# Sharing the first-block weight low-half splits between the Vector engine and GpSimd in a DLRM tower kernel

A Trainium2 kernel in raw Bass, reviewed for correctness before it was run.

## The reference

~~~python
import numpy as np
import jax
import jax.numpy as jnp
def _softmax(x, axis=-1):
    return jax.nn.softmax(x, axis=axis)
def _gelu(x):
    return jax.nn.gelu(x, approximate=True)
def _silu(x):
    return jax.nn.silu(x)
def _sigmoid(x):
    return jax.nn.sigmoid(x)
def _layernorm(x, axis=-1, eps=1e-05):
    m = jnp.mean(x, axis=axis, keepdims=True)
    v = jnp.var(x, axis=axis, keepdims=True)
    return (x - m) / jnp.sqrt(v + eps)
def _scatter_add(tgt, idx, src, axis=0):
    return tgt.at[idx].add(src)
def _segment_sum(src, seg, n):
    return jax.ops.segment_sum(src, seg, n)
kernel_name = 'mk_dlrm_tower_d1_rec_r8_758a94'
def setup_inputs(seed: int=0):
    np.random.seed(seed)
    _w = jnp.asarray
    def _rec_inputs():
        import jax
        import jax.numpy as jnp
        _tk = jax.random.key(seed)
        dense_ctx = jax.random.normal(jax.random.fold_in(_tk, 190), (2048, 16), jnp.float32)
        ids = jnp.stack([jax.random.randint(jax.random.fold_in(_tk, 200 + f), (2048,), 0, v, jnp.int32) for f, v in enumerate([1000, 1250, 1000, 12500, 12500, 1000, 1000, 1000, 12500, 12500, 1000, 125000, 1250, 125000, 1000, 1250, 1250, 1250, 125000, 12500, 1000, 12500, 1250, 1000, 1000, 12500, 1000, 1000, 1000, 12500, 1000, 1000, 1000, 1000, 1000, 1000, 1000, 1250, 1250, 1000])], axis=1)
        tbl_0 = 0.05 * jax.random.normal(jax.random.fold_in(_tk, 500 + 0), (1000, 64), jnp.float32)
        tbl_1 = 0.05 * jax.random.normal(jax.random.fold_in(_tk, 500 + 1), (1250, 64), jnp.float32)
        tbl_2 = 0.05 * jax.random.normal(jax.random.fold_in(_tk, 500 + 2), (1000, 64), jnp.float32)
        tbl_3 = 0.05 * jax.random.normal(jax.random.fold_in(_tk, 500 + 3), (12500, 64), jnp.float32)
        tbl_4 = 0.05 * jax.random.normal(jax.random.fold_in(_tk, 500 + 4), (12500, 64), jnp.float32)
        tbl_5 = 0.05 * jax.random.normal(jax.random.fold_in(_tk, 500 + 5), (1000, 64), jnp.float32)
        tbl_6 = 0.05 * jax.random.normal(jax.random.fold_in(_tk, 500 + 6), (1000, 64), jnp.float32)
        tbl_7 = 0.05 * jax.random.normal(jax.random.fold_in(_tk, 500 + 7), (1000, 64), jnp.float32)
        tbl_8 = 0.05 * jax.random.normal(jax.random.fold_in(_tk, 500 + 8), (12500, 64), jnp.float32)
        tbl_9 = 0.05 * jax.random.normal(jax.random.fold_in(_tk, 500 + 9), (12500, 64), jnp.float32)
        tbl_10 = 0.05 * jax.random.normal(jax.random.fold_in(_tk, 500 + 10), (1000, 64), jnp.float32)
        tbl_11 = 0.05 * jax.random.normal(jax.random.fold_in(_tk, 500 + 11), (125000, 64), jnp.float32)
        tbl_12 = 0.05 * jax.random.normal(jax.random.fold_in(_tk, 500 + 12), (1250, 64), jnp.float32)
        tbl_13 = 0.05 * jax.random.normal(jax.random.fold_in(_tk, 500 + 13), (125000, 64), jnp.float32)
        tbl_14 = 0.05 * jax.random.normal(jax.random.fold_in(_tk, 500 + 14), (1000, 64), jnp.float32)
        tbl_15 = 0.05 * jax.random.normal(jax.random.fold_in(_tk, 500 + 15), (1250, 64), jnp.float32)
        tbl_16 = 0.05 * jax.random.normal(jax.random.fold_in(_tk, 500 + 16), (1250, 64), jnp.float32)
        tbl_17 = 0.05 * jax.random.normal(jax.random.fold_in(_tk, 500 + 17), (1250, 64), jnp.float32)
        tbl_18 = 0.05 * jax.random.normal(jax.random.fold_in(_tk, 500 + 18), (125000, 64), jnp.float32)
        tbl_19 = 0.05 * jax.random.normal(jax.random.fold_in(_tk, 500 + 19), (12500, 64), jnp.float32)
        tbl_20 = 0.05 * jax.random.normal(jax.random.fold_in(_tk, 500 + 20), (1000, 64), jnp.float32)
        tbl_21 = 0.05 * jax.random.normal(jax.random.fold_in(_tk, 500 + 21), (12500, 64), jnp.float32)
        tbl_22 = 0.05 * jax.random.normal(jax.random.fold_in(_tk, 500 + 22), (1250, 64), jnp.float32)
        tbl_23 = 0.05 * jax.random.normal(jax.random.fold_in(_tk, 500 + 23), (1000, 64), jnp.float32)
        tbl_24 = 0.05 * jax.random.normal(jax.random.fold_in(_tk, 500 + 24), (1000, 64), jnp.float32)
        tbl_25 = 0.05 * jax.random.normal(jax.random.fold_in(_tk, 500 + 25), (12500, 64), jnp.float32)
        tbl_26 = 0.05 * jax.random.normal(jax.random.fold_in(_tk, 500 + 26), (1000, 64), jnp.float32)
        tbl_27 = 0.05 * jax.random.normal(jax.random.fold_in(_tk, 500 + 27), (1000, 64), jnp.float32)
        tbl_28 = 0.05 * jax.random.normal(jax.random.fold_in(_tk, 500 + 28), (1000, 64), jnp.float32)
        tbl_29 = 0.05 * jax.random.normal(jax.random.fold_in(_tk, 500 + 29), (12500, 64), jnp.float32)
        tbl_30 = 0.05 * jax.random.normal(jax.random.fold_in(_tk, 500 + 30), (1000, 64), jnp.float32)
        tbl_31 = 0.05 * jax.random.normal(jax.random.fold_in(_tk, 500 + 31), (1000, 64), jnp.float32)
        tbl_32 = 0.05 * jax.random.normal(jax.random.fold_in(_tk, 500 + 32), (1000, 64), jnp.float32)
        tbl_33 = 0.05 * jax.random.normal(jax.random.fold_in(_tk, 500 + 33), (1000, 64), jnp.float32)
        tbl_34 = 0.05 * jax.random.normal(jax.random.fold_in(_tk, 500 + 34), (1000, 64), jnp.float32)
        tbl_35 = 0.05 * jax.random.normal(jax.random.fold_in(_tk, 500 + 35), (1000, 64), jnp.float32)
        tbl_36 = 0.05 * jax.random.normal(jax.random.fold_in(_tk, 500 + 36), (1000, 64), jnp.float32)
        tbl_37 = 0.05 * jax.random.normal(jax.random.fold_in(_tk, 500 + 37), (1250, 64), jnp.float32)
        tbl_38 = 0.05 * jax.random.normal(jax.random.fold_in(_tk, 500 + 38), (1250, 64), jnp.float32)
        tbl_39 = 0.05 * jax.random.normal(jax.random.fold_in(_tk, 500 + 39), (1000, 64), jnp.float32)
        _rk = jax.random.fold_in(_tk, 7)
        W_top1 = 0.0354441 * jax.random.normal(jax.random.fold_in(_tk, 801), (796, 512), jnp.float32)
        W_top2 = 0.0441942 * jax.random.normal(jax.random.fold_in(_tk, 802), (512, 256), jnp.float32)
        W_top3 = 0.0625 * jax.random.normal(jax.random.fold_in(_tk, 803), (256, 1), jnp.float32)
        b_top1 = jnp.zeros((512,), jnp.float32)
        b_top2 = jnp.zeros((256,), jnp.float32)
        return (dense_ctx, ids, tbl_0, tbl_1, tbl_2, tbl_3, tbl_4, tbl_5, tbl_6, tbl_7, tbl_8, tbl_9, tbl_10, tbl_11, tbl_12, tbl_13, tbl_14, tbl_15, tbl_16, tbl_17, tbl_18, tbl_19, tbl_20, tbl_21, tbl_22, tbl_23, tbl_24, tbl_25, tbl_26, tbl_27, tbl_28, tbl_29, tbl_30, tbl_31, tbl_32, tbl_33, tbl_34, tbl_35, tbl_36, tbl_37, tbl_38, tbl_39, W_top1, b_top1, W_top2, b_top2, W_top3)
    dense_ctx, ids, tbl_0, tbl_1, tbl_2, tbl_3, tbl_4, tbl_5, tbl_6, tbl_7, tbl_8, tbl_9, tbl_10, tbl_11, tbl_12, tbl_13, tbl_14, tbl_15, tbl_16, tbl_17, tbl_18, tbl_19, tbl_20, tbl_21, tbl_22, tbl_23, tbl_24, tbl_25, tbl_26, tbl_27, tbl_28, tbl_29, tbl_30, tbl_31, tbl_32, tbl_33, tbl_34, tbl_35, tbl_36, tbl_37, tbl_38, tbl_39, W_top1, b_top1, W_top2, b_top2, W_top3 = _rec_inputs()
    def _L0_rec_setup():
        import jax, jax.numpy as jnp
        import numpy as np
        def _pair_indices(num_fields):
            i_idx, j_idx = np.triu_indices(num_fields, k=1)
            return (jnp.asarray(i_idx), jnp.asarray(j_idx))
        key = jax.random.key(seed)
        k1, k2 = jax.random.split(key)
        B, F, D = (256, 40, 64)
        P = F * (F - 1) // 2
        x = jax.random.normal(k1, (B, F, D), dtype=jnp.float32)
        W = jax.random.normal(k2, (P, D, D), dtype=jnp.float32) * (1.0 / np.sqrt(D))
        return {'x': x, 'W': W}
    _L0_rec_all = _L0_rec_setup()
    _L0_rec_in = {k: v for k, v in _L0_rec_all.items() if k in ('W',)}
    del _L0_rec_all
    return {'dense_ctx': dense_ctx, 'ids': ids, 'tbl_0': tbl_0, 'tbl_1': tbl_1, 'tbl_2': tbl_2, 'tbl_3': tbl_3, 'tbl_4': tbl_4, 'tbl_5': tbl_5, 'tbl_6': tbl_6, 'tbl_7': tbl_7, 'tbl_8': tbl_8, 'tbl_9': tbl_9, 'tbl_10': tbl_10, 'tbl_11': tbl_11, 'tbl_12': tbl_12, 'tbl_13': tbl_13, 'tbl_14': tbl_14, 'tbl_15': tbl_15, 'tbl_16': tbl_16, 'tbl_17': tbl_17, 'tbl_18': tbl_18, 'tbl_19': tbl_19, 'tbl_20': tbl_20, 'tbl_21': tbl_21, 'tbl_22': tbl_22, 'tbl_23': tbl_23, 'tbl_24': tbl_24, 'tbl_25': tbl_25, 'tbl_26': tbl_26, 'tbl_27': tbl_27, 'tbl_28': tbl_28, 'tbl_29': tbl_29, 'tbl_30': tbl_30, 'tbl_31': tbl_31, 'tbl_32': tbl_32, 'tbl_33': tbl_33, 'tbl_34': tbl_34, 'tbl_35': tbl_35, 'tbl_36': tbl_36, 'tbl_37': tbl_37, 'tbl_38': tbl_38, 'tbl_39': tbl_39, 'W_top1': W_top1, 'b_top1': b_top1, 'W_top2': W_top2, 'b_top2': b_top2, 'W_top3': W_top3, 'L0_rec_W': _L0_rec_in['W']}
def reference(dense_ctx, ids, tbl_0, tbl_1, tbl_2, tbl_3, tbl_4, tbl_5, tbl_6, tbl_7, tbl_8, tbl_9, tbl_10, tbl_11, tbl_12, tbl_13, tbl_14, tbl_15, tbl_16, tbl_17, tbl_18, tbl_19, tbl_20, tbl_21, tbl_22, tbl_23, tbl_24, tbl_25, tbl_26, tbl_27, tbl_28, tbl_29, tbl_30, tbl_31, tbl_32, tbl_33, tbl_34, tbl_35, tbl_36, tbl_37, tbl_38, tbl_39, W_top1, b_top1, W_top2, b_top2, W_top3, L0_rec_W):
    import jax
    import jax.numpy as jnp
    def _L0_rec_ref(x, W):
        import jax, jax.numpy as jnp
        import numpy as np
        def _pair_indices(num_fields):
            i_idx, j_idx = np.triu_indices(num_fields, k=1)
            return (jnp.asarray(i_idx), jnp.asarray(j_idx))
        B, F, D = x.shape
        i_idx, j_idx = _pair_indices(F)
        vi = x[:, i_idx, :]
        vj = x[:, j_idx, :]
        viW = jnp.einsum('bpd,pde->bpe', vi, W)
        out = jnp.einsum('bpe,bpe->bp', viW, vj)
        return out
    e = jnp.stack([tbl_0[ids[:, 0]], tbl_1[ids[:, 1]], tbl_2[ids[:, 2]], tbl_3[ids[:, 3]], tbl_4[ids[:, 4]], tbl_5[ids[:, 5]], tbl_6[ids[:, 6]], tbl_7[ids[:, 7]], tbl_8[ids[:, 8]], tbl_9[ids[:, 9]], tbl_10[ids[:, 10]], tbl_11[ids[:, 11]], tbl_12[ids[:, 12]], tbl_13[ids[:, 13]], tbl_14[ids[:, 14]], tbl_15[ids[:, 15]], tbl_16[ids[:, 16]], tbl_17[ids[:, 17]], tbl_18[ids[:, 18]], tbl_19[ids[:, 19]], tbl_20[ids[:, 20]], tbl_21[ids[:, 21]], tbl_22[ids[:, 22]], tbl_23[ids[:, 23]], tbl_24[ids[:, 24]], tbl_25[ids[:, 25]], tbl_26[ids[:, 26]], tbl_27[ids[:, 27]], tbl_28[ids[:, 28]], tbl_29[ids[:, 29]], tbl_30[ids[:, 30]], tbl_31[ids[:, 31]], tbl_32[ids[:, 32]], tbl_33[ids[:, 33]], tbl_34[ids[:, 34]], tbl_35[ids[:, 35]], tbl_36[ids[:, 36]], tbl_37[ids[:, 37]], tbl_38[ids[:, 38]], tbl_39[ids[:, 39]]], axis=1)
    z = _L0_rec_ref(e, L0_rec_W)
    z = z.reshape(z.shape[0], -1)
    h = jnp.concatenate([z, dense_ctx], axis=1)
    h = jnp.maximum(h @ W_top1 + b_top1, 0.0)
    h = jnp.maximum(h @ W_top2 + b_top2, 0.0)
    y = h @ W_top3
    return y
_drawn_inputs = setup_inputs
def setup_inputs(seed=0):
    import zlib
    import numpy as np
    out = dict(_drawn_inputs(seed))
    spreads = {'b_top1': (0.0, 0.1), 'b_top2': (0.0, 0.1)}
    factors = {}
    for name, (base, spread) in spreads.items():
        noise = np.random.default_rng([zlib.crc32(name.encode()), seed]).standard_normal(out[name].shape)
        drawn = base * np.exp(spread * noise) if base else spread * noise
        out[name] = jnp.asarray(drawn.astype(out[name].dtype))
    for name, factor in factors.items():
        out[name] = (out[name] * factor).astype(out[name].dtype)
    return out
~~~

## The kernel before

This version passed the check below.

~~~python
from contextlib import ExitStack
import concourse.bass as bass
import numpy as np
from concourse import mybir
ALU = mybir.AluOpType
ACT = mybir.ActivationFunctionType
F32 = mybir.dt.float32
F32R = mybir.dt.float32r
I32 = mybir.dt.int32
P = 128
FIELDS, DIM = 40, 64
DUOS = FIELDS // 2
BLOCK = 512
SUB = BLOCK // P
CHUNK = 8
W_SLOTS = 5
W_AHEAD = TAIL = 2
STACK_DUOS = 4
ROW_SLOTS = 10
U_SLOTS = 3
PROD_SLOTS = 8
LOOK = 3
LOOK_FIRST = [1] * 8 + [2] * 12
LOW_LAG = 1
VECTOR_LOWS = 12
EARLY = 3
TILES = [(i, m) for i in range(FIELDS - 2, -1, -1) for m in range(DUOS - 1, (i + 1) // 2 - 1, -1)]
NT = len(TILES)
GROUP = 8
GROUPS = NT // GROUP
PAIRS2 = NT // 2
CHUNKS = NT // CHUNK
K_GROUPS = 64 // GROUP
ZK = -(-NT // 64)
Z_LAST = NT - 64 * (ZK - 1)
DENSE_ROW = 96
FIRST_TILE = {i: min(t for t, (f, _) in enumerate(TILES) if f == i) for i in range(FIELDS - 1)}
LAST_TILE = {i: max(t for t, (f, _) in enumerate(TILES) if f == i) for i in range(FIELDS - 1)}
def pair_index(i, j):
    return i * (2 * FIELDS - i - 1) // 2 + j - i - 1
def z_place(t):
    k, r = divmod(t, 64)
    strips = 4 if k < ZK - 1 else 3
    return k, r % strips, 2 * (r // strips)
def duo_tiles_before(n):
    return n * n
def w1_rows(n_dense):
    rows = np.zeros((P, ZK), np.int32)
    for t, (i, m) in enumerate(TILES):
        k, strip, r = z_place(t)
        for par in range(2):
            j = 2 * m + par
            if j > i:
                rows[32 * strip + r + par, k] = pair_index(i, j)
    n_pairs = FIELDS * (FIELDS - 1) // 2
    rows[DENSE_ROW:DENSE_ROW + n_dense, ZK - 1] = n_pairs + np.arange(n_dense)
    return rows
def chunk_segments(c):
    out, t = [], CHUNK * c
    while t < CHUNK * (c + 1):
        i = TILES[t][0]
        n = min(LAST_TILE[i] + 1, CHUNK * (c + 1)) - t
        m_low = TILES[t + n - 1][1]
        out.append((t - CHUNK * c, i, m_low, n))
        t += n
    return out
def weight_place(t):
    c = t // CHUNK
    for pos, i, m_low, n in chunk_segments(c):
        if TILES[t][0] == i:
            return c % W_SLOTS, pos + TILES[t][1] - m_low
    raise AssertionError
def duos_at(first):
    at = {}
    for n in range(EARLY, DUOS):
        look = LOOK if not first else LOOK_FIRST[n]
        g = max(0, duo_tiles_before(n) // GROUP - look)
        if n >= STACK_DUOS:
            g = max(g, (duo_tiles_before(n - STACK_DUOS + 1) - 1) // GROUP + 1)
        assert g <= duo_tiles_before(n) // GROUP
        at.setdefault(g, []).append(n)
    return at
LOW_AT = {}
for _n in range(VECTOR_LOWS, DUOS):
    _k = min(max(_n + 1, 4 + duo_tiles_before(_n) // 12), _n + ROW_SLOTS - 1)
    LOW_AT.setdefault(_k, []).append(_n)
GATHERS_AT = {6: [10], 7: [11], 8: [12], 9: [13], 10: [14], 11: [15], 12: [16, 17], 13: [18, 19],
              14: [0, 1], 15: [2, 3], 16: [4, 5], 17: [6], 18: [7], 19: [8, 9]}
def order_of_period(first=False, last=False):
    mlp_at = {0: ("l1", 0, -1), 2: ("l1", 1, -1), 3: ("l1", 2, -1), 4: ("l1", 3, -1),
              5: ("l2", 0, -1), 6: ("l2", 1, -1), 8: ("l3", 0, -1)}
    g1, g2 = GROUPS - 2, GROUPS - 1
    if first:
        out = [("duo", 0, 0), ("duo", 1, 0), ("duo", 2, 0)]
    else:
        out = [("duo", 0, 0), ("main", g1, -1), ("duo", 1, 0), ("sum", g1 - 1, -1), ("duo", 2, 0),
               ("main", g2, -1), ("sum", g1, -1), ("sum", g2, -1)]
    if last:
        return [ev for ev in out if ev[0] != "duo"] + [mlp_at[k] for k in sorted(mlp_at)]
    for g in range(GROUPS - TAIL):
        duos = [("duo", n, 0) for n in duos_at(first).get(g, [])]
        out += duos[:1] + [("main", g, 0)] + duos[1:]
        if not first and g in mlp_at:
            out.append(mlp_at[g])
        if g:
            out.append(("sum", g - 1, 0))
        if g == GROUPS - 10:
            out.append(("dense", 0, 0))
    return out
def is_first(b):
    return isinstance(b, int) and b == 0
def fields_of(n):
    m = DUOS - 1 - n
    return [f for f in (2 * m + 1, 2 * m) if f < FIELDS - 1]
def odd_lows_at(order):
    at = {}
    for k, (what, n, _) in enumerate(order):
        if what == "duo":
            _, g, before = next(ev for ev in order[k:] if ev[0] == "main")
            pair = LOW_LAG
            if not before:
                pair = max(0, min(pair, (duo_tiles_before(n) - GROUP * g) // 2 - 1))
            at.setdefault((g, before, pair), []).append(n)
    return at
def turn_uses(order):
    events = [ev for ev in order if ev[0] in ("duo", "l1", "l2", "l3", "dense")]
    return {ev: u for u, ev in enumerate(events)}
def dlrm_tower(nc, dense_ctx, ids, tables, W_top1, b_top1, W_top2, b_top2, W_top3, W_pair,
               w1_row_ids, out):
    BATCH, N_DENSE = dense_ctx.shape
    H1, H2 = W_top2.shape
    M1, M2 = H1 // P, H2 // P
    NB = BATCH // BLOCK
    NS = BATCH // P
    assert M1 == 4 and M2 == 2 and GROUPS * GROUP == NT and CHUNKS * CHUNK == NT
    order_first, order_later, order_last = (order_of_period(first=True), order_of_period(),
                                            order_of_period(last=True))
    uses_first, uses_later, uses_last = map(turn_uses, (order_first, order_later, order_last))
    n_first, n_later = len(uses_first), len(uses_later)
    def moves(b, n):
        of_slot = [len(fields_of(k)) for k in range(n % STACK_DUOS, DUOS, STACK_DUOS)]
        return 2 * 16 * (sum(of_slot) * b + sum(of_slot[:n // STACK_DUOS + 1]))
    def mlp_bank(use):
        return u_ps[:, use, :] if use < 2 * U_SLOTS else turn_ps
    def turns_before(b):
        return 0 if is_first(b) else b * n_later + (n_first - n_later)
    with ExitStack() as ctx:
        def sb(name, shape, dt=F32):
            return ctx.enter_context(nc.sbuf_tensor(name, shape, dt))
        def psum(name, shape):
            return ctx.enter_context(nc.psum_tensor(name, shape, F32))
        def sem(name):
            return ctx.enter_context(nc.semaphore(name))
        u_ps = psum("u_ps", [P, 2 * U_SLOTS, BLOCK])
        z_ps = psum("z_ps", [P, BLOCK])
        turn_ps = psum("turn_ps", [P, BLOCK])
        rows = sb("rows", [P, ROW_SLOTS, SUB, P])
        x_exact = sb("x_exact", [P, DUOS, BLOCK])
        x_stack = sb("x_stack", [P, 2 * STACK_DUOS, 2, BLOCK], F32R)
        w_ring = sb("w_ring", [P, W_SLOTS, CHUNK * P], F32R)
        raw_or_h1 = sb("raw_or_h1", [P, 4, BLOCK])
        prod = sb("prod", [P, PROD_SLOTS, 2, BLOCK])
        z_sb = sb("z_sb", [P, ZK, BLOCK])
        h2_sb = sb("h2_sb", [P, M2, BLOCK])
        y_row = sb("y_row", [P, BLOCK])
        w1_sb = sb("w1_sb", [P, ZK, H1])
        w2_sb = sb("w2_sb", [P, M1, H2])
        w3_sb = sb("w3_sb", [P, M2])
        b1_sb = sb("b1_sb", [P, M1])
        b2_sb = sb("b2_sb", [P, M2])
        ident = sb("ident", [P, P])
        ones_both = sb("ones_both", [P, 62])
        ones_odd = sb("ones_odd", [P, 62])
        dense_all = sb("dense_all", [P, NS, N_DENSE])
        dense_blk = sb("dense_blk", [P, SUB, N_DENSE])
        ids_all = sb("ids_all", [P, NS, FIELDS], I32)
        ids_blk = [sb(f"ids_blk{h}", [P, SUB, FIELDS // 2], I32) for h in range(2)]
        w1_ids = sb("w1_ids", [P, ZK], I32)
        raw = raw_or_h1[0:DIM].rearrange("p a b -> p (a b)").rearrange("p (s c) -> p s c", s=2)
        h1_sb = raw_or_h1
        w_split = nc.dram_tensor("w_split", (CHUNKS, P, CHUNK * P), F32, kind="Internal").ap()
        ids_in = sem("ids_in")
        w1_ids_in = sem("w1_ids_in")
        dense_in = sem("dense_in")
        mlp_in = sem("mlp_in")
        w1_in = sem("w1_in")
        rows_in = [sem(f"rows_in{s}") for s in range(ROW_SLOTS)]
        raw_in = [sem(f"raw_in{s}") for s in range(2)]
        w_in = [sem(f"w_in{s}") for s in range(W_SLOTS)]
        w_out = [sem(f"w_out{s}") for s in range(W_SLOTS)]
        ids_copied = sem("ids_copied")
        rows_free = sem("rows_free")
        ident_zero = sem("ident_zero")
        ident_done = sem("ident_done")
        ones_zero = sem("ones_zero")
        ones_done = sem("ones_done")
        whi_done = sem("whi_done")
        wlo_done = sem("wlo_done")
        hi_done = sem("hi_done")
        lo_done = sem("lo_done")
        lo_odd_done = sem("lo_odd_done")
        dense_copied = sem("dense_copied")
        stacked = [sem(f"stacked{s}") for s in range(STACK_DUOS)]
        turned = sem("turned")
        turn_read = sem("turn_read")
        mains_done = sem("mains_done")
        prods_done = sem("prods_done")
        sums_done = sem("sums_done")
        z_read = sem("z_read")
        y_done = sem("y_done")
        y_out = sem("y_out")
        block = ctx.enter_context(nc.Block())
        @block.sync
        def _(sp):
            sp.dma_start(ids_all[:], ids.rearrange("(s p) f -> p s f", p=P)).then_inc(ids_in, 16)
            def load_raw(c):
                for pos, i, m_low, n in chunk_segments(c):
                    dst = raw[:, c % 2, pos * P:(pos + n) * P].rearrange("d (q e) -> d q e", e=DIM)
                    first, skip = 2 * m_low, 0
                    if first == i == 0:
                        sp.dma_start(dst[:, 0], W_pair[0]).then_inc(raw_in[c % 2], 16)
                        first, skip = 1, 1
                    lo = pair_index(i, first)
                    sp.dma_start(dst[:, skip:], W_pair[lo:lo + 2 * n - skip].rearrange(
                        "q d e -> d q e")).then_inc(raw_in[c % 2], 16)
            def load_small():
                sp.dma_start(w2_sb[:], W_top2.rearrange("(k p) n -> p k n", p=P)).then_inc(mlp_in, 16)
                sp.dma_start(w3_sb[:], W_top3.rearrange("(k p) o -> p (k o)", p=P),
                             allow_slow_non_contiguous=True).then_inc(mlp_in, 16)
                sp.dma_start(b1_sb[:], b_top1.rearrange("(m p) -> p m", p=P),
                             allow_slow_non_contiguous=True).then_inc(mlp_in, 16)
                sp.dma_start(b2_sb[:], b_top2.rearrange("(m p) -> p m", p=P),
                             allow_slow_non_contiguous=True).then_inc(mlp_in, 16)
                sp.dma_start(w1_ids[:], w1_row_ids).then_inc(w1_ids_in, 16)
                sp.dma_start(dense_all[:], dense_ctx.rearrange("(s p) f -> p s f", p=P)).then_inc(dense_in, 16)
            def pass_chunk(c):
                sp.wait_ge(wlo_done, c + 1)
                sp.sem_inc(w_in[c % W_SLOTS], 16)
                sp.dma_start(w_split[c], w_ring[:, c % W_SLOTS, :].bitcast(F32)).then_inc(w_out[c % W_SLOTS], 16)
                if c + 2 < CHUNKS:
                    load_raw(c + 2)
            def load_chunk(b, c):
                sp.wait_ge(mains_done, NT * b + CHUNK * (c + 1 - W_SLOTS))
                sp.dma_start(w_ring[:, c % W_SLOTS, :].bitcast(F32), w_split[c]).then_inc(w_in[c % W_SLOTS], 16)
            def move_across(b, n):
                def move(f, to_stack, from_stack):
                    own, other = (slice(0, DIM), slice(DIM, P)) if f % 2 == 0 else (slice(DIM, P), slice(0, DIM))
                    x = x_stack[:, 2 * (n % STACK_DUOS) + f % 2]
                    sp.dma_start(x[other, to_stack, :].bitcast(F32), x[own, from_stack, :].bitcast(F32)).then_inc(
                        stacked[n % STACK_DUOS], 16)
                sp.wait_ge(hi_done, DUOS * b + n + 1)
                for f in fields_of(n):
                    move(f, 1 - f % 2, f % 2)
                sp.wait_ge(lo_done, DUOS * b + n + 1)
                move(fields_of(n)[-1], 0, 1)
                if n >= 1:
                    sp.wait_ge(lo_odd_done, (DUOS - 1) * b + n)
                    move(fields_of(n)[0], 1, 0)
            def run_period(b, order):
                for what, n, before in order:
                    c = n + W_AHEAD
                    if what == "duo":
                        move_across(b, n)
                    elif what == "main" and is_first(b):
                        for split in WEIGHTS_AT.get(n + 1, []):
                            pass_chunk(split)
                    elif what == "main" and c < CHUNKS:
                        load_chunk(b + before, c)
                    elif what == "main" and order is not order_last:
                        load_chunk(b, c - CHUNKS)
            load_raw(0)
            load_raw(1)
            load_small()
            for c in WEIGHTS_AT[0]:
                pass_chunk(c)
            run_period(0, order_first)
            for s in range(W_SLOTS):
                sp.wait_ge(w_out[s], 16 * (CHUNKS // W_SLOTS))
            with sp.Fori(1, NB) as b:
                run_period(b, order_later)
        @block.gpsimd
        def _(pool):
            nc.gpsimd.memset(ident[:], 0.0).then_inc(ident_zero, 1)
            pool.wait_ge(ident_zero, 1)
            nc.gpsimd.affine_select(out=ident[:], in_=ident[:], compare_op=ALU.not_equal, fill=1.0,
                                    base=0, pattern=[[-1, P]], channel_multiplier=1).then_inc(ident_done, 1)
            def copy_ids(b, half):
                nc.gpsimd.tensor_copy(
                    ids_blk[half][:],
                    ids_all[:, bass.ds(b * SUB, SUB), (1 - half) * FIELDS // 2:(2 - half) * FIELDS // 2],
                ).then_inc(ids_copied, 1)
                pool.wait_ge(ids_copied, 2 * b + half + 1)
            def gather(n, par):
                half = n // ROW_SLOTS
                f = 2 * (DUOS - 1 - n) + par
                at = f - (1 - half) * FIELDS // 2
                for s in range(SUB):
                    nc.gpsimd.indirect_dma_start(
                        rows[:, n % ROW_SLOTS, s, par * DIM:(par + 1) * DIM], None, tables[f],
                        bass.IndirectOffsetOnAxis(ap=ids_blk[half][:, s, at:at + 1], axis=0),
                    ).then_inc(rows_in[n % ROW_SLOTS], 16)
            def low_half(b, n):
                pool.wait_ge(hi_done, DUOS * b + n + 1)
                x = x_stack[0:DIM, 2 * (n % STACK_DUOS)]
                nc.gpsimd.tensor_tensor(x[:, 1, :], x_exact[0:DIM, n, :], x[:, 0, :].bitcast(F32),
                                        ALU.subtract).then_inc(lo_done, 1)
            def gather_duo(b, n, uses_before, uses, between=()):
                half = n // ROW_SLOTS
                if n % ROW_SLOTS == 0:
                    if not is_first(b):
                        for s in range(ROW_SLOTS):
                            pool.wait_ge(rows_in[s], 2 * SUB * 16 * (2 * b + half - 1))
                    copy_ids(b, half)
                if half == 1:
                    pool.wait_ge(turned, turns_before(b) + uses["duo", n - ROW_SLOTS, 0] + 1)
                elif not is_first(b):
                    pool.wait_ge(turned, turns_before(b - 1) + uses_before["duo", n + ROW_SLOTS, 0] + 1)
                pool.sem_inc(rows_free, 1)
                gather(n, 1)
                for low in between:
                    if low == VECTOR_LOWS:
                        pool.wait_ge(lo_done, VECTOR_LOWS)
                    low_half(0, low)
                gather(n, 0)
            pool.wait_ge(ids_in, 16)
            for k in range(DUOS + ROW_SLOTS):
                if k < DUOS:
                    gather_duo(0, k, None, uses_first, LOW_AT.get(k, []))
                else:
                    gather_duo(1, k - DUOS, uses_first, None, LOW_AT.get(k, []))
                if k == DUOS + 1:
                    pool.wait_ge(w1_ids_in, 16)
                    for t in range(ZK):
                        nc.gpsimd.indirect_dma_start(
                            w1_sb[:, t, :], None, W_top1,
                            bass.IndirectOffsetOnAxis(ap=w1_ids[:, t:t + 1], axis=0)).then_inc(w1_in, 16)
            with pool.Fori(1, NB - 1) as b:
                for n in range(DUOS):
                    low_half(b, n)
                    for k in GATHERS_AT.get(n, []):
                        if k >= ROW_SLOTS:
                            gather_duo(b, k, uses_later, uses_later)
                        else:
                            gather_duo(b + 1, k, uses_later, uses_later)
            for n in range(DUOS):
                low_half(NB - 1, n)
                for k in GATHERS_AT.get(n, []):
                    if k >= ROW_SLOTS:
                        gather_duo(NB - 1, k, uses_later, uses_later)
        @block.tensor
        def _(pe):
            def turn_bank(b, use):
                if not (is_first(b) and use == 0):
                    pe.wait_ge(turn_read, turns_before(b) + use)
                return turn_ps
            def duo(b, n, use):
                bank = turn_bank(b, use)
                pe.wait_ge(rows_in[n % ROW_SLOTS], 2 * SUB * 16 * (2 * b + n // ROW_SLOTS + 1))
                for s in range(SUB):
                    op = pe.transpose(bank[:, s * P:(s + 1) * P], rows[:, n % ROW_SLOTS, s, :], ident[:])
                op.then_inc(turned, 1)
            def main(b, g):
                for t in range(GROUP * g, GROUP * g + GROUP):
                    i, m = TILES[t]
                    c = t // CHUNK
                    q = t // 2
                    if t % CHUNK == 0:
                        pe.wait_ge(w_in[c % W_SLOTS], b * (16 * CHUNKS // W_SLOTS) + 16 * (c // W_SLOTS + 1))
                    n = DUOS - 1 - i // 2
                    if t == duo_tiles_before(n):
                        pe.wait_ge(hi_done, DUOS * b + n + 1)
                        pe.wait_ge(lo_done, DUOS * b + n + 1)
                        if n >= 1:
                            pe.wait_ge(lo_odd_done, (DUOS - 1) * b + n)
                        pe.wait_ge(stacked[n % STACK_DUOS], moves(b, n))
                    if t % 2 == 0 and q >= U_SLOTS:
                        pe.wait_ge(prods_done, PAIRS2 * b + q - U_SLOTS + 1)
                    elif t % 2 == 0 and not is_first(b):
                        held = max(h for h in range(PAIRS2) if h % U_SLOTS == q)
                        pe.wait_ge(prods_done, PAIRS2 * b + held - PAIRS2 + 1)
                    slot, pos = weight_place(t)
                    w = w_ring[:, slot, pos * P:(pos + 1) * P]
                    x = x_stack[:, 2 * (n % STACK_DUOS) + i % 2]
                    u = u_ps[:, 2 * (q % U_SLOTS) + t % 2, :]
                    pe.matmul(u, w, x[:, 0, :], start=True, stop=False)
                    pe.matmul(u, w, x[:, 1, :], start=False, stop=True).then_inc(mains_done, 1)
            def sums(b, g):
                for t in range(GROUP * g, GROUP * g + GROUP):
                    i, m = TILES[t]
                    k, strip, row = z_place(t)
                    if t % 2 == 0:
                        pe.wait_ge(prods_done, PAIRS2 * b + t // 2 + 1)
                    if t == 64 * k and not (is_first(b) and k == 0):
                        pe.wait_ge(z_read, ZK * b + k)
                    ones = ones_odd if i == 2 * m else ones_both
                    strips = 4 if k < ZK - 1 else 3
                    r = t - 64 * k
                    tiles = 64 if k < ZK - 1 else Z_LAST
                    op = pe.matmul(z_ps[32 * strip:32 * strip + 32, :], ones[:, 30 - row:62 - row],
                                   prod[:, t // 2 % PROD_SLOTS, t % 2, :],
                                   start=(r < strips), stop=(r >= tiles - strips))
                op.then_inc(sums_done, 1)
            def mlp(b, ev, use):
                if b is not NB:
                    bank = turn_bank(b, use)
                else:
                    bank = mlp_bank(use)
                    if ev in (("l2", 0, -1), ("l3", 0, -1)):
                        pe.wait_ge(turn_read, turns_before(b) + use)
                if ev[0] == "l1":
                    if ev[1] == 0:
                        pe.wait_ge(w1_in, 16 * ZK)
                        pe.wait_ge(mlp_in, 64)
                    cols = slice(ev[1] * P, (ev[1] + 1) * P)
                    for k in range(ZK):
                        if ev[1] == 0 and k in (0, ZK - 1):
                            pe.wait_ge(z_read, ZK * (b - 1) + (ZK - 1 if k == 0 else ZK))
                        op = pe.matmul(bank[:], w1_sb[:, k, cols], z_sb[:, k, :], start=(k == 0), stop=(k == ZK - 1))
                elif ev[0] == "l2":
                    cols = slice(ev[1] * P, (ev[1] + 1) * P)
                    for k in range(M1):
                        op = pe.matmul(bank[:], w2_sb[:, k, cols], h1_sb[:, k, :], start=(k == 0), stop=(k == M1 - 1))
                else:
                    for k in range(M2):
                        op = pe.matmul(bank[0:1, :], w3_sb[:, k:k + 1], h2_sb[:, k, :],
                                       start=(k == 0), stop=(k == M2 - 1))
                op.then_inc(turned, 1)
            def dense(b, use):
                bank = turn_bank(b, use)
                pe.wait_ge(dense_copied, b + 1)
                for s in range(SUB):
                    op = pe.transpose(bank[0:N_DENSE, s * P:(s + 1) * P], dense_blk[:, s, :], ident[:])
                op.then_inc(turned, 1)
            def run_period(b, order, uses):
                for ev in order:
                    what, n, before = ev
                    if what == "duo":
                        duo(b, n, uses[ev])
                    elif what == "main":
                        main(b + before, n)
                    elif what == "sum":
                        sums(b + before, n)
                    elif what == "dense":
                        dense(b, uses[ev])
                    elif what in ("l1", "l2", "l3"):
                        mlp(b, ev, uses[ev])
            pe.wait_ge(ident_done, 1)
            pe.wait_ge(ones_done, 1)
            run_period(0, order_first, uses_first)
            with pe.Fori(1, NB) as b:
                run_period(b, order_later, uses_later)
            run_period(NB, order_last, uses_last)
        @block.vector
        def _(dve):
            nc.vector.memset(ones_both[:], 0.0)
            nc.vector.memset(z_sb[DENSE_ROW:P, ZK - 1, :], 0.0).then_inc(ones_zero, 1)
            nc.vector.memset(ones_odd[:], 0.0).then_inc(ones_zero, 1)
            dve.wait_ge(ones_zero, 2)
            nc.vector.memset(ones_both[0:DIM, 30:31], 1.0)
            nc.vector.memset(ones_both[DIM:P, 31:32], 1.0)
            nc.vector.memset(ones_odd[DIM:P, 31:32], 1.0).then_inc(ones_done, 1)
            def weight_low(c):
                dve.wait_ge(whi_done, c + 1)
                slot = w_ring[:, c % W_SLOTS, :]
                nc.vector.tensor_tensor(slot[DIM:P], raw[:, c % 2, :], slot[0:DIM].bitcast(F32),
                                        ALU.subtract).then_inc(wlo_done, 1)
            def low_half_even(n):
                dve.wait_ge(hi_done, n + 1)
                x = x_stack[0:DIM, 2 * (n % STACK_DUOS)]
                nc.vector.tensor_tensor(x[:, 1, :], x_exact[0:DIM, n, :], x[:, 0, :].bitcast(F32),
                                        ALU.subtract).then_inc(lo_done, 1)
            def low_half_odd(b, n):
                dve.wait_ge(hi_done, DUOS * b + n + 1)
                x = x_stack[DIM:P, 2 * (n % STACK_DUOS) + 1]
                nc.vector.tensor_tensor(x[:, 0, :], x_exact[DIM:P, n, :], x[:, 1, :].bitcast(F32),
                                        ALU.subtract).then_inc(lo_odd_done, 1)
            def products(b, q, x_ready):
                t = 2 * q
                for tt in (t, t + 1):
                    n = DUOS - 1 - TILES[tt][1]
                    if TILES[tt][0] == 2 * TILES[tt][1]:
                        dve.wait_ge(turn_read, x_ready(n))
                dve.wait_ge(mains_done, NT * b + t + 2)
                if not (is_first(b) and q < PROD_SLOTS):
                    dve.wait_ge(sums_done, GROUPS * b + (t - 2 * PROD_SLOTS) // GROUP + 1)
                n0, n1 = (DUOS - 1 - TILES[tt][1] for tt in (t, t + 1))
                bank = 2 * (q % U_SLOTS)
                if n1 == n0 + 1:
                    op = nc.vector.tensor_tensor(prod[:, q % PROD_SLOTS], u_ps[:, bank:bank + 2, :],
                                                 x_exact[:, n0:n0 + 2, :], ALU.mult)
                else:
                    nc.vector.tensor_tensor(prod[:, q % PROD_SLOTS, 0], u_ps[:, bank, :], x_exact[:, n0, :], ALU.mult)
                    op = nc.vector.tensor_tensor(prod[:, q % PROD_SLOTS, 1], u_ps[:, bank + 1, :],
                                                 x_exact[:, n1, :], ALU.mult)
                op.then_inc(prods_done, 1)
            def run_period(b, order, uses):
                lows = odd_lows_at(order)
                for what, n, before in order:
                    def x_ready(duo):
                        return turns_before(b) + (uses["duo", duo, 0] + 1 if not before else 0)
                    if what == "main":
                        for pair in range(GROUP // 2):
                            for duo in lows.get((n, before, pair), []):
                                if is_first(b) and duo < VECTOR_LOWS:
                                    low_half_even(duo)
                                if duo >= 1:
                                    low_half_odd(b, duo)
                            products(b + before, GROUP // 2 * n + pair, x_ready)
                        if is_first(b):
                            for c in WEIGHTS_AT.get(n + 1, []):
                                weight_low(c)
            for c in WEIGHTS_AT[0]:
                weight_low(c)
            run_period(0, order_first, uses_first)
            with dve.Fori(1, NB) as b:
                run_period(b, order_later, uses_later)
            run_period(NB, order_last, uses_last)
        @block.scalar
        def _(act):
            def weight_high(c):
                act.wait_ge(raw_in[c % 2], 16 * RAW_DMAS[c])
                if c >= W_SLOTS:
                    act.wait_ge(mains_done, CHUNK * (c - W_SLOTS + 1))
                    act.wait_ge(w_out[c % W_SLOTS], 16 * (c // W_SLOTS))
                nc.scalar.copy(w_ring[0:DIM, c % W_SLOTS, :], raw[:, c % 2, :]).then_inc(whi_done, 1)
            def turn_bank(b, use):
                act.wait_ge(turned, turns_before(b) + use + 1)
                return turn_ps
            def duo(b, n, use):
                first = is_first(b)
                bank = turn_bank(b, use)
                if not first:
                    t = FIRST_TILE[0] + n
                    act.wait_ge(prods_done, PAIRS2 * (b - 1) + t // 2 + 1)
                nc.scalar.copy(x_exact[:, n, :], bank[:]).then_inc(turn_read, 1)
                if n >= STACK_DUOS:
                    act.wait_ge(mains_done, NT * b + duo_tiles_before(n - STACK_DUOS + 1))
                elif not first:
                    held = max(h for h in range(DUOS) if h % STACK_DUOS == n)
                    act.wait_ge(mains_done, NT * (b - 1) + duo_tiles_before(held + 1))
                act.wait_ge(turn_read, turns_before(b) + use + 1)
                for f in fields_of(n):
                    at, hi = (slice(0, DIM), 0) if f % 2 == 0 else (slice(DIM, P), 1)
                    x = x_stack[:, 2 * (n % STACK_DUOS) + f % 2]
                    op = nc.scalar.copy(x[at, hi, :], x_exact[at, n, :])
                op.then_inc(hi_done, 1)
            def move_z(b, k):
                act.wait_ge(sums_done, GROUPS * b + min(K_GROUPS * (k + 1), GROUPS))
                rows_used = P if k < ZK - 1 else DENSE_ROW
                nc.scalar.copy(z_sb[0:rows_used, k, :], z_ps[0:rows_used, :]).then_inc(z_read, 1)
            def mlp(b, ev, use):
                bank = turn_bank(b, use) if b is not NB else mlp_bank(use)
                if b is NB:
                    act.wait_ge(turned, turns_before(b) + use + 1)
                if ev[0] == "l1":
                    if ev[1] == 0:
                        act.wait_ge(wlo_done, CHUNKS)
                    nc.scalar.activation(h1_sb[:, ev[1], :], bank[:], ACT.Relu,
                                         bias=b1_sb[:, ev[1]:ev[1] + 1]).then_inc(turn_read, 1)
                elif ev[0] == "l2":
                    nc.scalar.activation(h2_sb[:, ev[1], :], bank[:], ACT.Relu,
                                         bias=b2_sb[:, ev[1]:ev[1] + 1]).then_inc(turn_read, 1)
                else:
                    nc.scalar.copy(y_row[0:1, :], bank[0:1, :]).then_inc(turn_read, 1)
                    act.wait_ge(turn_read, turns_before(b) + use + 1)
                    act.dma_start(out.rearrange("n o -> o n")[:, bass.ds((b - 1) * BLOCK, BLOCK)],
                                  y_row[0:1, :]).then_inc(y_out, 16)
            def dense(b, use):
                bank = turn_bank(b, use)
                if not is_first(b):
                    act.wait_ge(y_out, 16 * b)
                nc.scalar.copy(z_sb[DENSE_ROW:DENSE_ROW + N_DENSE, ZK - 1, :], bank[0:N_DENSE]).then_inc(turn_read, 1)
            def copy_dense(b):
                if not is_first(b):
                    act.wait_ge(turned, turns_before(b))
                nc.scalar.copy(dense_blk[:], dense_all[:, bass.ds(b * SUB, SUB), :]).then_inc(dense_copied, 1)
            def run_period(b, order, uses):
                for ev in order:
                    what, n, before = ev
                    if what == "duo":
                        duo(b, n, uses[ev])
                    elif what == "main":
                        if is_first(b):
                            for c in WEIGHTS_AT.get(n + 1, []):
                                weight_high(c)
                        if n == 6:
                            copy_dense(b)
                    elif what == "sum":
                        if n % K_GROUPS == K_GROUPS - 1 or n == GROUPS - 1:
                            move_z(b + before, n // K_GROUPS)
                    elif what == "dense":
                        dense(b, uses[ev])
                    else:
                        mlp(b, ev, uses[ev])
            for c in WEIGHTS_AT[0]:
                weight_high(c)
            act.wait_ge(dense_in, 16)
            act.wait_ge(mlp_in, 64)
            act.wait_ge(ones_zero, 2)
            run_period(0, order_first, uses_first)
            with act.Fori(1, NB) as b:
                run_period(b, order_later, uses_later)
            run_period(NB, order_last, uses_last)
            act.wait_ge(y_out, 16 * NB)
WEIGHTS_AT = {}
for _c in range(CHUNKS):
    WEIGHTS_AT.setdefault(max(0, _c - W_SLOTS + 1), []).append(_c)
_dmas = [len(chunk_segments(c)) for c in range(CHUNKS)]
for _c in range(CHUNKS):
    for _pos, _i, _m, _n in chunk_segments(_c):
        if _i == 0 and _m == 0:
            _dmas[_c] += 1
RAW_DMAS = [sum(_dmas[c % 2:c + 1:2]) for c in range(CHUNKS)]
def kernel(**inputs):
    import concourse.bacc as bacc
    from concourse.bass_utils import run_bass_kernel_spmd
    nc = bacc.Bacc("TRN2", target_bir_lowering=False, num_devices=1)
    arrays = {}
    def dram(name, a):
        arrays[name] = np.ascontiguousarray(a)
        return nc.dram_tensor(name, a.shape, mybir.dt.from_np(arrays[name].dtype), kind="ExternalInput").ap()
    args = {k: dram("in_" + k, np.asarray(v)) for k, v in inputs.items()}
    tables = [args[f"tbl_{f}"] for f in range(FIELDS)]
    rows = dram("w1_row_ids", w1_rows(args["dense_ctx"].shape[1]))
    out = nc.dram_tensor("out_y", (args["dense_ctx"].shape[0], 1), F32, kind="ExternalOutput").ap()
    dlrm_tower(nc, args["dense_ctx"], args["ids"], tables, args["W_top1"], args["b_top1"], args["W_top2"],
               args["b_top2"], args["W_top3"], args["L0_rec_W"], rows, out)
    r = run_bass_kernel_spmd(nc, [arrays], core_ids=[0])
    return r.results[0]["out_y"]
~~~

## The change

The first block splits each pair-weight chunk into a rounded high half, written by the scalar engine, and a residual low half, which until now the Vector engine always computed. This change moves the low halves of the thirteen odd chunks from 25 to 49 to GpSimd, slotted between its gathers by the table `POOL_CHUNKS_AT`, to take load off the Vector engine. A separate semaphore `wlo_pool_done` counts the GpSimd halves, and the waits on `wlo_done` in `pass_chunk` and in the first MLP layer are rebased to match.

~~~diff
--- before.py
+++ after.py
@@ -85,8 +85,11 @@
     _k = min(max(_n + 1, 4 + duo_tiles_before(_n) // 12), _n + ROW_SLOTS - 1)
     LOW_AT.setdefault(_k, []).append(_n)
 GATHERS_AT = {6: [10], 7: [11], 8: [12], 9: [13], 10: [14], 11: [15], 12: [16, 17], 13: [18, 19],
               14: [0, 1], 15: [2, 3], 16: [4, 5], 17: [6], 18: [7], 19: [8, 9]}
+POOL_CHUNKS_AT = {21: [25], 22: [27], 23: [29], 24: [31], 25: [33], 26: [35], 27: [37], 28: [39, 41],
+                  29: [43, 45, 47], 30: [49]}
+POOL_CHUNKS = [c for k in sorted(POOL_CHUNKS_AT) for c in POOL_CHUNKS_AT[k]]
 def order_of_period(first=False, last=False):
     mlp_at = {0: ("l1", 0, -1), 2: ("l1", 1, -1), 3: ("l1", 2, -1), 4: ("l1", 3, -1),
               5: ("l2", 0, -1), 6: ("l2", 1, -1), 8: ("l3", 0, -1)}
     g1, g2 = GROUPS - 2, GROUPS - 1
@@ -195,8 +198,9 @@
         ones_zero = sem("ones_zero")
         ones_done = sem("ones_done")
         whi_done = sem("whi_done")
         wlo_done = sem("wlo_done")
+        wlo_pool_done = sem("wlo_pool_done")
         hi_done = sem("hi_done")
         lo_done = sem("lo_done")
         lo_odd_done = sem("lo_odd_done")
         dense_copied = sem("dense_copied")
@@ -233,9 +237,12 @@
                              allow_slow_non_contiguous=True).then_inc(mlp_in, 16)
                 sp.dma_start(w1_ids[:], w1_row_ids).then_inc(w1_ids_in, 16)
                 sp.dma_start(dense_all[:], dense_ctx.rearrange("(s p) f -> p s f", p=P)).then_inc(dense_in, 16)
             def pass_chunk(c):
-                sp.wait_ge(wlo_done, c + 1)
+                if c in POOL_CHUNKS:
+                    sp.wait_ge(wlo_pool_done, POOL_CHUNKS.index(c) + 1)
+                else:
+                    sp.wait_ge(wlo_done, c + 1 - sum(k < c for k in POOL_CHUNKS))
                 sp.sem_inc(w_in[c % W_SLOTS], 16)
                 sp.dma_start(w_split[c], w_ring[:, c % W_SLOTS, :].bitcast(F32)).then_inc(w_out[c % W_SLOTS], 16)
                 if c + 2 < CHUNKS:
                     load_raw(c + 2)
@@ -303,8 +310,13 @@
                 pool.wait_ge(hi_done, DUOS * b + n + 1)
                 x = x_stack[0:DIM, 2 * (n % STACK_DUOS)]
                 nc.gpsimd.tensor_tensor(x[:, 1, :], x_exact[0:DIM, n, :], x[:, 0, :].bitcast(F32),
                                         ALU.subtract).then_inc(lo_done, 1)
+            def weight_low(c):
+                pool.wait_ge(whi_done, c + 1)
+                nc.gpsimd.tensor_tensor(w_ring[DIM:P, c % W_SLOTS, :], raw[:, c % 2, :],
+                                        w_ring[0:DIM, c % W_SLOTS, :].bitcast(F32),
+                                        ALU.subtract).then_inc(wlo_pool_done, 1)
             def gather_duo(b, n, uses_before, uses, between=()):
                 half = n // ROW_SLOTS
                 if n % ROW_SLOTS == 0:
                     if not is_first(b):
@@ -323,8 +335,10 @@
                     low_half(0, low)
                 gather(n, 0)
             pool.wait_ge(ids_in, 16)
             for k in range(DUOS + ROW_SLOTS):
+                for c in POOL_CHUNKS_AT.get(k, []):
+                    weight_low(c)
                 if k < DUOS:
                     gather_duo(0, k, None, uses_first, LOW_AT.get(k, []))
                 else:
                     gather_duo(1, k - DUOS, uses_first, None, LOW_AT.get(k, []))
@@ -333,8 +347,10 @@
                     for t in range(ZK):
                         nc.gpsimd.indirect_dma_start(
                             w1_sb[:, t, :], None, W_top1,
                             bass.IndirectOffsetOnAxis(ap=w1_ids[:, t:t + 1], axis=0)).then_inc(w1_in, 16)
+            for c in POOL_CHUNKS_AT[DUOS + ROW_SLOTS]:
+                weight_low(c)
             with pool.Fori(1, NB - 1) as b:
                 for n in range(DUOS):
                     low_half(b, n)
                     for k in GATHERS_AT.get(n, []):
@@ -507,9 +523,10 @@
                                     low_half_odd(b, duo)
                             products(b + before, GROUP // 2 * n + pair, x_ready)
                         if is_first(b):
                             for c in WEIGHTS_AT.get(n + 1, []):
-                                weight_low(c)
+                                if c not in POOL_CHUNKS:
+                                    weight_low(c)
             for c in WEIGHTS_AT[0]:
                 weight_low(c)
             run_period(0, order_first, uses_first)
             with dve.Fori(1, NB) as b:
@@ -553,9 +570,10 @@
                 if b is NB:
                     act.wait_ge(turned, turns_before(b) + use + 1)
                 if ev[0] == "l1":
                     if ev[1] == 0:
-                        act.wait_ge(wlo_done, CHUNKS)
+                        act.wait_ge(wlo_done, CHUNKS - len(POOL_CHUNKS))
+                        act.wait_ge(wlo_pool_done, len(POOL_CHUNKS))
                     nc.scalar.activation(h1_sb[:, ev[1], :], bank[:], ACT.Relu,
                                          bias=b1_sb[:, ev[1]:ev[1] + 1]).then_inc(turn_read, 1)
                 elif ev[0] == "l2":
                     nc.scalar.activation(h2_sb[:, ev[1], :], bank[:], ACT.Relu,
~~~

## The check

The check is the build for the chip, then a run in the instruction-level simulator with its race detector on. The run must end, and the outputs must be finite and agree with the reference within bounds. The ways it can end:

A. it passes
B. a data race: two accesses to the same memory (SBUF, PSUM or DRAM) that nothing orders, a PSUM bank conflict among them
C. a semaphore race: a wait that different increments can meet, or an increment or clear that is not ordered with a wait and can change what the wait sees
D. deadlock or hang: instructions wait on each other for ever, whether the build finds the cycle, the simulator stops, or the run times out
E. NaN or inf turns up in an output or on the way
F. wrong values: finite, but they differ from the reference by more than the check allows
G. a read of memory that was never written or still holds another tile's data, or an access out of bounds
H. the build refuses the kernel: no space, an operand or instruction that the hardware rules do not allow, or a check of the builder such as low-precision accumulation
I. the chip stops the program with an error

## The review, before the run

**Sizes.** NT = 400, GROUPS = CHUNKS = 50, NB = 4. Chunk c ≥ 5 is split at the event `main` c-5 of the first period, on ACT, on DVE unless c is in `POOL_CHUNKS`, and on SP.

**Counts.** `POOL_CHUNKS` is 25, 27, …, 49, which is 13 entries.
- DVE makes the other 37 increments of `wlo_done`.
- `c + 1 - sum(k < c for k in POOL_CHUNKS)` gives 25 at c=24, 26 at c=26 and 37 at c=48, each equal to DVE's running count.
- ACT's final waits are 37 and 13, which also match.
- Each semaphore has one incrementing engine, in order, so no wait can be met by the wrong increment.

**Memory.** No new race appears.
- Pool's `weight_low` waits `whi_done >= c + 1`. ACT reached that after `raw_in`, `mains_done` and `w_out` for the slot, so the raw data has landed and the old slot contents are no longer in use.
- `load_raw(c + 2)` and the `w_split` store follow the `wlo_pool_done` wait.
- PE gets `w_in` only after that wait.
- `h1_sb` shares memory with `raw`, and the rebased waits guard it.

**Operands and numerics.** The subtraction is the same as on DVE. Both inputs start at partition 0 and the output starts at 64. DVE already ran this shape, but Pool's earlier `low_half` stayed on partitions 0–63. That leaves a small chance of a refusal. PSUM is not involved.

**Order across queues.** This deserves the least trust. Pool now holds up SP's `pass_chunk`, which feeds ACT's raw data. Pool itself waits on ACT in `low_half` through `pool.wait_ge(hi_done, DUOS * b + n + 1)`.

`LOW_AT` evaluates to {16:[12], 18:[13], 20:[14], 22:[15], 25:[16], 26:[17], 27:[18], 28:[19]}. `duos_at(True)` puts duos 14 to 19 before mains 22, 26, 30, 34, 38 and 43. Before duo n at group g, ACT must finish `weight_high` up to chunk g+4. An odd chunk c needs `load_raw(c)`, which SP issues in `pass_chunk(c - 2)`.

| Duo low (Pool k) | ACT must first finish odd chunk | so Pool must have done | placed at |
|---|---|---|---|
| 14 (20) | 25 | none (23 is on DVE) | fine |
| 15 (22) | 29 | 27 | k=22, ahead of the low |
| 16 (25) | 33 | 31 | k=24 |
| 17 (26) | 37 | 35 | k=26, ahead of the low |
| 18 (27) | 41 | 39 | k=28, too late |
| 19 (28) | 47 | 45 | k=29, too late |

Row 18 closes a cycle:
- At k=27 Pool runs `weight_low(37)` and then `gather_duo(1, 7, …, [18])`. Its `low_half(0, 18)` waits for `hi_done >= 19`.
- ACT raises `hi_done` to 19 in duo 18, before main 38. At main 36 it must first run `weight_high(41)`, which waits `raw_in[1]` for `RAW_DMAS[41]`.
- That count needs `load_raw(41)`, issued only in `pass_chunk(39)`. SP waits there for `wlo_pool_done >= 8`.
- The eighth increment is Pool's `weight_low(39)`, the first item at k=28, behind the blocked `low_half(0, 18)`.

No other code issues `load_raw(41)`, no other engine raises `hi_done`, and Pool's queue is in order. Pool stays at `hi_done` 18 of 19, SP at `wlo_pool_done` 7 of 8, and ACT at `raw_in[1]`. DVE then stops in `weight_low(42)`, and PE runs out of free `u_ps` slots.

The previous version had no such cycle. DVE did low 39 at main 34 without needing Pool to be past `low_half(0, 18)`. Moving only chunk 39 would not be enough, because row 19 has the same fault with 43 and 45.

Other Pool waits, such as `turned` for duo n+10 at k = 20 + n, are met by this point.

Chances: A 3%, B 1%, C 1%, D 91%, E 0.5%, F 0.5%, G 0.5%, H 2%, I 0.5%.

Forecast: D

## The result

The version deadlocked.

~~~text
DeadlockException: Deadlock detected!
simulate(): machine quiescent with 42 timeline(s) still parked — deadlock:
  core 0 I-1638: parked on SemWait { wait: SyncWait { sync_type: semaphore, id: 136, ant_name: Some("hi_done"), wait_mode: sem_ge_imm, wait_value: Some(19), wait_reg: None }, receive_overhead_ns: 35 }
  core 0 I-1640: parked on DeviceAcquire { device: Engine { engine: Pool, component: WAIT_STAGE }, role: OTHER, parts: DeviceParts { mask: 65535, mode: 0 } }
  core 0 I-368: parked on SemWait { wait: SyncWait { sync_type: semaphore, id: 135, ant_name: Some("wlo_pool_done"), wait_mode: sem_ge_imm, wait_value: Some(8), wait_reg: None }, receive_overhead_ns: 0 }
  core 0 I-4184: parked on DeviceAcquire { device: Engine { engine: PE, component: WAIT_STAGE }, role: OTHER, parts: DeviceParts { mask: 65535, mode: 0 } }
  core 0 I-4184: parked on SemWait { wait: SyncWait { sync_type: semaphore, id: 147, ant_name: Some("prods_done"), wait_mode: sem_ge_imm, wait_value: Some(153), wait_reg: None }, receive_overhead_ns: 29 }
  core 0 I-4185: parked on DeviceAcquire { device: Engine { engine: PE, component: WAIT_STAGE }, role: OTHER, parts: DeviceParts { mask: 65535, mode: 0 } }
  core 0 I-4186: parked on DeviceAcquire { device: Engine { engine: PE, component: WAIT_STAGE }, role: OTHER, parts: DeviceParts { mask: 65535, mode: 0 } }
  core 0 I-4187: parked on DeviceAcquire { device: Engine { engine: PE, component: WAIT_STAGE }, role: OTHER, parts: DeviceParts { mask: 65535, mode: 0 } }
  core 0 I-4189: parked on DeviceAcquire { device: Engine { engine: PE, component: WAIT_STAGE }, role: OTHER, parts: DeviceParts { mask: 65535, mode: 0 } }
  core 0 I-4190: parked on DeviceAcquire { device: Engine { engine: PE, component: WAIT_STAGE }, role: OTHER, parts: DeviceParts { mask: 65535, mode: 0 } }
  core 0 I-4192: parked on DeviceAcquire { device: Engine { engine: PE, component: WAIT_STAGE }, role: OTHER, parts: DeviceParts { mask: 65535, mode: 0 } }
  core 0 I-4193: parked on DeviceAcquire { device: Engine { engine: PE, component: WAIT_STAGE }, role: OTHER, parts: DeviceParts { mask: 65535, mode: 0 } }
  core 0 I-4198: parked on DeviceAcquire { device: Engine { engine: PE, component: ISSUE_QUEUE }, role: OTHER, parts: DeviceParts { mask: 65535, mode: 0 } }
  core 0 I-7817: parked on SemWait { wait: SyncWait { sync_type: semaphore, id: 133, ant_name: Some("whi_done"), wait_mode: sem_ge_imm, wait_value: Some(43), wait_reg: None }, receive_overhead_ns: 7 }
  core 0 I-7819: parked on DeviceAcquire { de
~~~

## The repair

A later version passed the same check. Against the failing version:

~~~diff
--- before.py
+++ after.py
@@ -86,8 +86,8 @@
     LOW_AT.setdefault(_k, []).append(_n)
 GATHERS_AT = {6: [10], 7: [11], 8: [12], 9: [13], 10: [14], 11: [15], 12: [16, 17], 13: [18, 19],
               14: [0, 1], 15: [2, 3], 16: [4, 5], 17: [6], 18: [7], 19: [8, 9]}
-POOL_CHUNKS_AT = {21: [25], 22: [27], 23: [29], 24: [31], 25: [33], 26: [35], 27: [37], 28: [39, 41],
-                  29: [43, 45, 47], 30: [49]}
+POOL_CHUNKS_AT = {21: [25], 22: [27], 23: [29], 24: [31], 25: [33], 26: [35], 27: [37, 39], 28: [41, 43, 45],
+                  29: [47], 30: [49]}
 POOL_CHUNKS = [c for k in sorted(POOL_CHUNKS_AT) for c in POOL_CHUNKS_AT[k]]
 def order_of_period(first=False, last=False):
     mlp_at = {0: ("l1", 0, -1), 2: ("l1", 1, -1), 3: ("l1", 2, -1), 4: ("l1", 3, -1),
~~~

## Why

The fault is where `POOL_CHUNKS_AT` places chunk 39: `28: [39, 41]`. The semaphore counts are right, but Pool's queue order closes a cycle through SP and ACT.

Code order on each engine, first period:

- **Pool, k=27.** `weight_low(37)` runs first, then `gather_duo(1, 7, …)`. Between its two gathers comes `low_half(0, 18)`, because `LOW_AT` gives k = min(max(19, 4 + 324//12), 18 + 10 - 1) = 27 for duo 18. It waits on `hi_done` for 0 + 18 + 1 = 19. `weight_low(39)` is the first item of k=28, behind that wait.
- **SP.** `WEIGHTS_AT` holds chunk c at index c-4, so `pass_chunk(39)` is at main 34. Its wait is `POOL_CHUNKS.index(c) + 1` = 8. `load_raw(41)` is issued only after that wait, at the end of the same call.
- **ACT.** `weight_high(41)` is at main 36 and waits for the raw data that `load_raw(41)` brings. For duo 18, `duos_at` gives 324//8 - 2 = 38, so the copy that raises `hi_done` to 19 stands before main 38, behind `weight_high(41)`.

Pool therefore waits for ACT's duo 18. ACT stands before it, in `weight_high(41)`, waiting for a load that SP has not issued. SP waits for Pool's eighth increment, which lies behind Pool's wait.

The message shows two of these three waits exactly: `hi_done` at 19 and `wlo_pool_done` at 8. The visible text ends before any line for ACT's `raw_in` wait, so that link comes from the code.

Two other lines agree:

- `whi_done` at 43 is DVE in `weight_low(42)`, at the end of main 37. It skips 41, and ACT has stopped at 41 increments.
- `prods_done` at 153 is PE at q = 155, t = 310, in main 38. DVE stopped after the products of main 37, with 4 · 38 = 152 increments made.

Both follow from the cycle. The remaining visible PE lines and the line that names Pool fit instructions held at or behind these waits; the last visible line is cut off before it names an engine.

The repair changes only the table: `27: [37, 39], 28: [41, 43, 45]` and `29: [47]`.

- **39 moves to k=27**, ahead of `low_half(0, 18)`. There it needs `whi_done` 40. `weight_high(39)` is at main 34. It needs tiles through main 34 and the load in `pass_chunk(37)`, which waits on `weight_low(37)` just before. None of that needs duo 18's high half. SP then passes 39, loads 41, and ACT can reach duo 18.
- **43 and 45 move to k=28**, ahead of `low_half(0, 19)`. Duo 19 stands before main 43, so ACT must first finish `weight_high(47)` at main 42. That needs the load in `pass_chunk(45)`, and so Pool's `weight_low(45)`. The raw data of 45 in turn comes from `pass_chunk(43)`. In the failing version both were at k=29, behind `low_half(0, 19)` at k=28, which makes a second cycle of the same form.
- **41 and 47 keep their k.** Their lines change only because their neighbours move.

This is a cure: the order now lets each wait be met, and the later version passed. No wait was weakened.

No run moves 39 alone, so the second cycle rests on this arithmetic and was not run by itself. The deadlock ended the run early, but the passing version has the same operands and waits for the Pool split, so nothing else there was at fault under this check.

## On a chip

Yes: the cycle is in semaphore waits and in-order queues, not in a checker's rule, so the kernel should hang and the execute should time out. This rests on the code and on the Trainium skill's page "Debugging Trainium Hangs", which names an unsatisfiable set of semaphore waits as a cause of kernel hangs; it was not run on a chip.

## The review in hindsight

The review was right in both letter and cause. The deciding step was the table that set each Pool low half against the odd chunk ACT must finish first. It gave "18 (27) | 41 | 39 | k=28, too late", and then followed `load_raw(41)` back to `pass_chunk(39)`.

It predicted Pool at `hi_done` 19, SP at `wlo_pool_done` 8 and DVE in `weight_low(42)`. The message shows waits on `hi_done` 19, `wlo_pool_done` 8 and `whi_done` 43; it does not name the engine on these lines, but the code assigns them to these three. PE short of `u_ps` slots fits the `prods_done` wait at 153.

It also said that moving only chunk 39 would not be enough because of 43 and 45. The repair moves exactly these three chunks. That agrees with the claim, though no run tests it alone. Its findings on counts, memory and operands stand, since the passing version keeps those lines.

## What to carry to other kernels

When work moves to another engine's in-order queue, matching increments against waits is not enough: list what stands ahead of the moved item in its new queue, and what those waits need. Follow indirect links as well, such as a load issued only after a wait on the moved work. Repeat the check for every entry of a placement table, because here chunks 25 to 37 kept their places in the passing version, while chunk 39 closed the cycle and, by the arithmetic above, 43 and 45 would have closed a second.
